# A change to a kernel

A Trainium2 kernel in raw Bass. Each change is traced through the code before it is run; then its result is given, and at the end why.

## The inputs

From the reference program:

~~~python
kernel_name = 'mk_gnn_resnorm_d2_gnn_r64_11d99d'
~~~

The reference program's inputs, by name, type and shape:

~~~text
x: float32 [50000, 256]
src: int32 [25000]
dst: int32 [25000]
edge_weight: float32 [25000]
node_vec: float32 [50000]
L0_gnn_W_mean: float32 [256, 256]
L0_gnn_b_mean: float32 [256]
L0_gnn_W_ego: float32 [256, 128]
L0_gnn_b_ego: float32 [128]
L0_gnn_W_nb: float32 [256, 128]
L0_gnn_b_nb: float32 [128]
L0_gnn_gate_weight: float32 []
L0_gnn_gate_bias: float32 []
L1_gnn_W1: float32 [4, 256, 256]
L1_gnn_b1: float32 [4, 256]
L1_gnn_W2: float32 [4, 256, 64]
L1_gnn_b2: float32 [4, 64]
L1_gnn_A1: float32 [4, 129, 129]
L1_gnn_ab1: float32 [4, 129]
L1_gnn_A2: float32 [4, 129, 1]
L1_gnn_ab2: float32 [4, 1]
~~~

## The kernel

This version passes the check below. Parts that the changes do not touch are left out, as marked.

~~~python
import numpy as np
import concourse.bass as bass
from concourse import mybir
from contextlib import ExitStack
F32, F32R, F16 = mybir.dt.float32, mybir.dt.float32r, mybir.dt.float16
BF16, I32 = mybir.dt.bfloat16, mybir.dt.int32
ALU, ACT = mybir.AluOpType, mybir.ActivationFunctionType
AX = mybir.AxisListType
P, D = 128, 256
HEADS, HID, FEAT = 4, 256, 64
ATT = 2 * FEAT + 1
EPS = 1e-5
HALF = 5
CHUNK = 4
class Steps:
    def __init__(self, eng, sem, base=0):
        self.eng, self.sem, self.base, self.n = eng, sem, base, 0
    def done(self, ins):
        ins.then_inc(self.sem, 1)
        self.n += 1
    def wait(self, back=0):
        self.eng.wait_ge(self.sem, self.base + (self.n - back))
# ... lines 23 to 34 left out
def skewed(eng, n, unroll, stages):
    def step(j, q):
        for fn, lag in stages:
            t = j * unroll + (q - lag)
            if not isinstance(t, int) or 0 <= t < n:
                fn(t, (q - lag) % unroll)
    rounds, left = n // unroll, n % unroll
    for j in range(min(2, rounds)):
        for q in range(unroll):
            step(j, q)
    if rounds > 2:
        with eng.Fori(2, rounds) as j:
            for q in range(unroll):
                step(j, q)
    for q in range(left + max(lag for _, lag in stages)):
        step(rounds, q)
def straight(n, unroll, stages):
    for k in range(n + max(lag for _, lag in stages)):
        for fn, lag in stages:
            if 0 <= k - lag < n:
                fn(k - lag, (k - lag) % unroll)
def after(t, k):
    return not isinstance(t, int) or t >= k
def row1(ap):
    return ap.unsqueeze(0)
def build(nc, x, src, dst, edge_weight, node_vec, W_mean, b_mean, W_ego, b_ego, W_nb, b_nb, gate_weight,
          gate_bias, W1, b1, W2, b2, A1, ab1, A2, ab2, out):
    N, E = x.shape[0], src.shape[0]
    NT = N // P
# ... lines 64 to 66 left out
    ET = EC + 1
# ... lines 68 to 70 left out
    with ExitStack() as ctx:
        def sb(n, s, d=F32):
            return ctx.enter_context(nc.sbuf_tensor(n, s, d))
        def sem(n):
            return ctx.enter_context(nc.semaphore(n))
        part = [ExitStack()]
        def tmp(n, s, d=F32):
            return part[0].enter_context(nc.sbuf_tensor(n, s, d))
# ... lines 79 to 81 left out
        bank = [ctx.enter_context(nc.psum_tensor(f"bank{i}", [P, 512], F32)) for i in range(8)]
        U = D + P
# ... lines 84 to 90 left out
        DIG = 256
        ident = sb("ident", [P, P])
        iota_d = sb("iota_d", [P, DIG], F16)
        iota_p = sb("iota_p", [P, 1])
        below = sb("below", [P, P])
        zero_row = sb("zero_row", [P, U])
        NB = 512
        AB = HEADS * ATT
        bias_all = sb("bias_all", [P, NB])
# ... lines 100 to 105 left out
        eps_c = sb("eps_c", [P, 1])
        b1c = sb("b1c", [P, 2 * HEADS])
# ... lines 108 to 113 left out
        ab2b = sb("ab2b", [P, HEADS])
# ... lines 115 to 120 left out
        head_end = sb("head_end", [P, ET])
        pad_neg = sb("pad_neg", [P, ET])
        head_n = sb("head_n", [P, 4])
# ... lines 124 to 133 stand in the diff
        row_r, row_nb = sb("row_r", [P, NT + 1]), sb("row_nb", [P, NT + 1])
        dig = sb("dig", [P, 2, ET])
        earlier16 = sb("earlier16", [P, P], F16)
        rest16 = sb("rest16", [P, P], F16)
        ones16 = sb("ones16", [P, P], F16)
        one_row = sb("one_row", [P, DIG])
        BASE = 1 << 15
        assert P * ET < BASE
        ident16 = sb("ident16", [P, P], F16)
# ... lines 143 to 153 left out
        CLEARS = 19
# ... lines 155 to 162 left out
        planes_ready, nibbles_counted, spread_ready, counted = (sem(n) for n in (
            "planes_ready nibbles_counted spread_ready counted").split())
        dve1 = sem("dve1")
# ... lines 166 to 172 stand in the diff
            def _(sp):
                n = [0]
                def load(dst_, src_):
                    sp.dma_start(dst_, src_).then_inc(in_sem, 16)
# ... lines 177 to 339 left out
        XB = 3
        X = [tmp(f"X{s}", [P, HALF, D]) for s in range(XB)]
        H = [tmp(f"H{s}", [P, HALF, U]) for s in range(2)]
        XR = 4
# ... lines 344 to 396 left out
        AC = 8
        acc = [tmp(f"acc{q}", [P, D]) for q in range(AC)]
        cn = [tmp(f"cn{q}", [P, U]) for q in range(RS)]
        AR = 4
# ... lines 401 to 416 left out
        NODE, PRODS = (1, 2, 3), (5, 6, 7)
# ... lines 418 to 427 left out
        with nc.Block() as block:
# ... lines 429 to 867 left out
            def _(pe):
                t_ = nc.tensor
                def turn(p):
                    if p:
                        pe.wait_ge(xt_copied, p)
                    for t in range(2 * p, min(2 * p + 2, NT + 1)):
                        h, k = t // HALF, t % HALF
                        if k == 0:
                            pe.wait_ge(x_in[h % XB], (h // XB + 1) * 16)
                        for c in range(2):
                            o = t % 2 * D + c * P
                            ins = t_.transpose(bank[0][:, o:o + P], X[h % XB][:, k, c * P:(c + 1) * P], ident[:, :])
                    ins.then_inc(xt_ready, 1)
# ... lines 881 to 955 left out
                def product_carry():
                    pe.wait_ge(turned_out, PAIRS + 1)
                    for c in range(2):
                        ins = t_.matmul(bank[6][:, 0:384], accT[0][:, 0, c * P:(c + 1) * P], w_nb[:, c, :],
# ... lines 960 to 981 left out
                for b in NODE:
                    ins = t_.matmul(bank[b][:, 0:384], ident[:, :], w_node[:, 0, :], start=True, stop=True)
# ... lines 984 to 989 left out
        US = ET // 2
# ... lines 991 to 993 left out
        u_x = [tmp(f"u_x{s}", [P, 4, D]) for s in range(2)]
        u_st = tmp("u_st", [P, 4, 6])
        u_mv = [tmp(f"u_mv{s}", [P, 4, 2]) for s in range(2)]
# ... lines 997 to 1004 stand in the diff
        w_most, w_least = tmp("w_most", [P, MB]), tmp("w_least", [P, MB])
        w_pow, w_up = tmp("w_pow", [P, MB], I32), tmp("w_up", [P, MB], I32)
        w_down = tmp("w_down", [P, MB])
        w_turned, up_ready, up_rows, rows_read, w1_scaled = (sem(n) for n in (
            "w1_turned w1_up_ready w1_up_rows w1_rows_read w1_scaled").split())
        hidT = [tmp(f"hidT{m}", [P, 512]) for m in range(8)]
# ... lines 1011 to 1016 left out
        h_in = [sem(f"h_in{s}") for s in range(2)]
        last_in, last_done = sem("last_in"), sem("last_done")
        OU, OLEFT = NT // OS, NT % OS
        assert OU == US - 1 and 0 < OLEFT < OS
        att = tmp("att", [P, AB])
        ajunk = tmp("ajunk", [P, AB])
        d_slot = tmp("d_slot", [P, 2, HEADS])
        u_full = sem("u_full")
# ... lines 1025 to 1036 stand in the diff
            @block.gpsimd
            def _(pool):
                g = nc.gpsimd
                def fetch(u, s):
                    if after(u, 2):
# ... lines 1042 to 1066 left out
                skewed(pool, US, 2, [(gate, 1), (fetch, 0)])
            @block.sync
            def _(sp):
                def keep_x(u, s):
# ... lines 1071 to 1076 stand in the diff
                                 feat[s][:, :, :]).then_inc(f_out[s], 16)
                def load_h(u, s):
                    if after(u, 2):
                        sp.wait_ge(o_done, u * OS - OS)
                    if isinstance(u, int) and u == OU:
                        sp.dma_start(h_row[s][:, 0:OLEFT, :], h_main[:, OU * OS:NT, 1, 0:D]).then_inc(h_in[s], 16)
                    else:
                        sp.dma_start(h_row[s][:, :, :], h_main[:, bass.ds(u * OS, OS), 1, 0:D]).then_inc(h_in[s], 16)
                def keep_o(u, s):
                    if isinstance(u, int) and u == OU:
                        sp.wait_ge(o_done, NT)
                        sp.dma_start(o_main[:, OU * OS:NT, :], o_row[s][:, 0:OLEFT, :]).then_inc(o_out[s], 16)
                    else:
# ... lines 1090 to 1096 stand in the diff
                    sp.wait_ge(o_out[s], US // 2 * 16)
                sp.wait_ge(last_done, 1)
                sp.dma_start(out[N - P:N], o_last[:, :]).then_inc(o_out[0], 16)
                sp.wait_ge(o_out[0], US // 2 * 16 + 16)
            @block.scalar
            def _(act):
                a = nc.scalar
                def root(u, s):
                    act.wait_ge(v_mv, u * 4 + 4)
                    a.activation(u_sd[:, :], u_mv[s][:, :, 1], ACT.Sqrt, bias=eps_c[:, 0:1]).then_inc(v_sd, 1)
# ... lines 1107 to 1130 stand in the diff
                    if after(u, 2):
                        act.wait_ge(a_ready, u * 2 - 2)
                        act.wait_ge(f_ready, u * 2 - 2)
                    for h in range(2):
                        a.activation(catT[s][:, k, h, :, :], bank[4 + k][:, h * 2 * P:(h + 1) * 2 * P]
                                     .rearrange("p (b e) -> p b e", b=2), ACT.Identity,
                                     bias=b2c[:, 2 * k + h:2 * k + h + 1]).then_inc(cat_ready, 1)
                def seed(u, b):
# ... lines 1139 to 1147 left out
                def seed_1(u, s):
# ... lines 1149 to 1151 left out
                def relu_2(u, s):
                    relu(u, 2)
                def relu_4(u, s):
                    relu(u, 4)
                def relu_6(u, s):
# ... lines 1157 to 1159 left out
                def features_1(u, s):
                    features(u, s, 1)
                def norm_o(u, s, k):
# ... lines 1163 to 1167 left out
                    if not left or k < OLEFT:
                        t = u * OS + k
                        a.activation(o_row[s][:, k, :], h_row[s][:, k, :], ACT.Identity, bias=row_nb[:, bass.ds(t, 1)],
                                     scale=row_r[:, bass.ds(t, 1)]).then_inc(o_done, 1)
# ... lines 1172 to 1175 left out
                def norm_o_2(u, s):
                    norm_o(u, s, 2)
                def norm_o_3(u, s):
                    norm_o(u, s, 3)
                act.wait_ge(last_in, 16)
# ... lines 1181 to 1189 stand in the diff
                def stat(u, s):
                    dve.wait_ge(u_gated, u + 1)
                    if after(u, 2):
                        dve.wait_ge(v_x, u * 4 - 4)
                    dve.sem_inc(dve_hop, 1)
# ... lines 1195 to 1203 left out
                def scale(u, s):
                    dve.wait_ge(v_sd, u + 1)
                    if after(u, 1):
                        dve.wait_ge(v_x, u * 4)
                    v.reciprocal(u_r[:, :], u_sd[:, :]).then_inc(v_r, 1)
                    dve.wait_ge(v_r, u + 1)
                    v.scalar_tensor_tensor(out=u_nb[:, :], in0=u_mv[s][:, :, 0], scalar=-1.0, in1=u_r[:, :],
# ... lines 1211 to 1224 stand in the diff
                        dve.wait_ge(f_out[s], (u - s) * 8)
                    at = FEAT + 32 * part
                    for e in range(4):
                        ins = v.transpose(feat[s][e * 32:(e + 1) * 32, :, :]
                                          .rearrange("p b (h f) -> p h b f", h=HEADS)[:, :, :, at - FEAT:at - FEAT + 32],
                                          catT[s][at:at + 32, :, :, :, e * 32:(e + 1) * 32]
                                          .rearrange("p k h b e -> p (k h) b e"))
                    ins.then_inc(f_ready, 1)
                def dots(u, s, b):
# ... lines 1234 to 1242 left out
                    for h in range(HEADS):
                        sl = slice(h * ATT, (h + 1) * ATT)
                        v.scalar_tensor_tensor(out=ajunk[:, sl], in0=att[:, sl], scalar=0.0, in1=a2b[:, sl],
                                               op0=ALU.max, op1=ALU.mult, accum_out=d_slot[:, b, h:h + 1])\
# ... lines 1247 to 1255 stand in the diff
                    relu(u, 3)
                def relu_5(u, s):
# ... lines 1258 to 1301 stand in the diff
                    dots(u, s, 1)
                st = Steps(dve, dve1, dve_at[0])
                def scale_w1():
# ... lines 1305 to 1329 left out
                    for i in range(2):
                        sl = slice(i * 512, (i + 1) * 512)
                        for c in range(2):
                            v.tensor_tensor(w1f[:, c, sl], w1f[:, c, sl], bank[i][:, :], ALU.mult)\
                                .then_inc(rows_read, 1)
                    dve.wait_ge(rows_read, 4)
                    st.done(v.tensor_copy(w1h[:, :, :], w1f[:, :, :]))
                    st.wait()
                    st.done(v.tensor_tensor(w1l[:, :, :], w1f[:, :, :], w1h[:, :, :], ALU.subtract))
# ... lines 1339 to 1373 stand in the diff
                def features(u, k):
                    if k == 0:
                        pe.wait_ge(act_hid, u * 4 + 4)
                        pe.wait_ge(dve_hid, u * 4 + 4)
                        if after(u, 1):
                            pe.wait_ge(cat_ready, u * 4)
                    for h in range(2):
                        for c in range(2):
                            m = 2 * (2 * k + h) + c
                            for side in range(2):
                                ins = t_.matmul(bank[4 + k][side * FEAT:(side + 1) * FEAT, h * 2 * P:(h + 1) * 2 * P],
# ... lines 1385 to 1387 left out
                def scores(u, s, b):
                    pe.wait_ge(cat_ready, u * 4 + 4)
                    pe.wait_ge(s_seeded, u * 4 + 2 * b + 2)
                    for k in range(2):
                        for h in range(2):
                            ins = t_.matmul(bank[6 + k][:, h * ATT:(h + 1) * ATT], catT[s][:, k, h, b, :],
# ... lines 1394 to 1406 left out
                def hidden_3_4(u, s):
                    hidden(u, s, 3)
                    hidden(u, s, 4)
                def hidden_5(u, s):
                    hidden(u, s, 5)
                def scores_1(u, s):
                    scores(u, s, 1)
                def hidden_6(u, s):
                    hidden(u, s, 6)
                def hidden_7(u, s):
                    hidden(u, s, 7)
                for k in range(2):
                    ins = t_.matmul(bank[6 + k][:, 0:AB // 2], ident[:, :], ab1b[:, 0:AB // 2], start=True, stop=True)
                ins.then_inc(opened_s, 1)
                for m in range(MB):
                    for c in range(2):
                        o = (2 * m + c) % 4 * P
                        ins = t_.transpose(bank[2 + m // 2][:, o:o + P], w1f[:, c, m * P:(m + 1) * P], ident[:, :])
                ins.then_inc(w_turned, 1)
                pe.wait_ge(up_ready, 1)
                for m in range(MB):
                    o = m % 4 * P
                    ins = t_.transpose(bank[m // 4][:, o:o + P],
# ... lines 1430 to 1493 stand in the diff
                def load(u, s):
                    if u >= RING:
                        sp.wait_ge(z_seeded, u - (RING - 1))
                        sp.wait_ge(val_ready, u - (RING - 1))
                    sp.dma_start(er[s][:, :, :], edge_tab[bass.ds(u * 2, 2)].rearrange("b p d -> p b d"))\
                        .then_inc(er_in[s], 16)
                straight(ET // 2, RING, [(load, 0)])
            @block.gpsimd
# ... lines 1502 to 1507 stand in the diff
                def put(t, q):
                    s = t // 2 % RING
                    pool.wait_ge(zo_ready, t + 1)
                    pool.sem_inc(pool_hop, 1)
                    g.indirect_dma_start(out=out, out_offset=bass.IndirectOffsetOnAxis(idx_s[:, t, 3:4], 0),
                                         in_=zo[s][:, q, :], in_offset=None, bounds_check=last,
# ... lines 1514 to 1516 left out
                g.indirect_dma_start(out=out, out_offset=bass.IndirectOffsetOnAxis(fix_i[:, 1:2], 0),
                                     in_=fix_o[:, :], in_offset=None, bounds_check=last, oob_is_err=False)\
                    .then_inc(fo_out, 16)
                for s in range(RING):
                    pool.wait_ge(zo_out[s], SLOTS[s] * 32 + IN0[s])
                pool.wait_ge(fo_out, 16)
# ... lines 1523 to 1531 stand in the diff
                        act.wait_ge(zo_ready, 2 * (u - RING) + 2)
                    elif u == 0:
                        act.wait_ge(z_opened, 1)
                    a.activation(bank[Z0 + s][:, :].rearrange("p (b d) -> p b d", b=2), er[s][:, :, 0:D], ACT.Copy)\
                        .then_inc(z_seeded, 1)
                def choose(u, s):
                    if after(u, 2):
                        act.wait_ge(head_used, u * 2 - 2)
                    for k in range(2):
# ... lines 1541 to 1549 stand in the diff
                        act.wait_ge(zo_out[s], u // RING * 32 + IN0[s])
                    for k in range(2):
# ... lines 1552 to 1558 stand in the diff
                a.activation(fix_o[:, :], fix_z[:, :], ACT.Identity, bias=fix_s[:, 3:4], scale=fix_s[:, 2:3])\
                    .then_inc(fo_ready, 1)
            @block.vector
            def _(dve):
                v = nc.vector
                st = Steps(dve, dve1, dve_at[0])
# ... lines 1565 to 1611 stand in the diff
                    dve.sem_inc(dve_hop, 1)
                    v.tensor_tensor(val[s][:, :, :].rearrange("p b (h f) -> p b h f", h=HEADS),
                                    er[s][:, :, D:2 * D].rearrange("p b (h f) -> p b h f", h=HEADS),
                                    wgt[:, bass.ds(u * 2, 2), :].unsqueeze(3).to_broadcast([P, 2, HEADS, FEAT]),
                                    ALU.mult).then_inc(val_ready, 1)
                def add(u, s):
                    dve.wait_ge(val_ready, u + 1)
# ... lines 1619 to 1627 left out
                def stat(u, s):
                    dve.wait_ge(z_ready, u + 1)
                    for k in range(2):
                        v.bn_stats(z_st[:, 2 * s + k, :], bank[Z0 + s][:, k * D:(k + 1) * D]).then_inc(zst, 1)
                def aggr(u, s):
                    dve.wait_ge(zst, u * 2 + 2)
# ... lines 1634 to 1639 stand in the diff
                        dve.wait_ge(zo_ready, 2 * (u - RING) + 2)
                    v.reciprocal(z_r[:, 2 * s:2 * s + 2], z_d[:, 2 * s:2 * s + 2]).then_inc(zr, 1)
                def shift(u, s):
                    dve.wait_ge(zr, u + 1)
                    v.scalar_tensor_tensor(out=z_b[:, 2 * s:2 * s + 2], in0=z_mv[:, 2 * s:2 * s + 2, 0], scalar=-1.0,
                                           in1=z_r[:, 2 * s:2 * s + 2], op0=ALU.mult, op1=ALU.mult).then_inc(znb, 1)
                def finish(u, s):
                    if u == ET // 2 - 1:
                        dve.wait_ge(agg_ready, ET)
                        v.tensor_tensor(tail[:, :].rearrange("p (h f) -> p h f", h=HEADS),
# ... lines 1650 to 1658 stand in the diff
                                        bank[0][:, 0:D].rearrange("p (h f) -> p h f", h=HEADS),
                                        fix_w[:, 2, :].unsqueeze(2).to_broadcast([P, HEADS, FEAT]), ALU.mult))
                st.wait()
                st.done(v.tensor_scalar(fix_w[:, 0, :], fix_w[:, 0, :], 1e-10, None, ALU.add))
# ... lines 1663 to 1678 left out
                st.done(v.reciprocal(fix_s[:, 2:3], fix_s[:, 1:2]))
                st.wait()
                v.scalar_tensor_tensor(out=fix_s[:, 3:4], in0=fix_mv[:, 0:1], scalar=-1.0, in1=fix_s[:, 2:3],
                                       op0=ALU.mult, op1=ALU.mult).then_inc(fnb, 1)
            @block.tensor
# ... lines 1684 to 1691 stand in the diff
                    pe.wait_ge(agg_ready, u * 2 + 2)
                    t_.matmul(bank[Z0 + s][:, :], ident[:, :], agg[s][:, :, :].rearrange("p b d -> p (b d)"),
                              start=False, stop=True, skip_group_check=True).then_inc(z_ready, 1)
                def heads(u, s):
                    for k in range(2):
                        pe.wait_ge(pick_ready, u * 2 + (k + 1))
# ... lines 1698 to 1729 left out
~~~

## The check

Each version is built for the chip and then run in the instruction-level simulator with its race detector on. The run must end, and the outputs must be finite and agree with the reference within bounds. A version can fail by a data race, a semaphore race, a deadlock, NaN or inf, wrong values, a read of memory that it has not written, or a refusal by the build. The simulator fills memory that was never written with NaN and refuses most reads of bytes that still belong to an earlier tile.

## Change 1, to the kernel above

~~~diff
--- before.py
+++ after.py
@@ -124,10 +124,6 @@
         fix_i = sb("fix_i", [P, 4], I32)
         earlier_same = sb("earlier_same", [P, P])
         score = sb("score", [P, ET, HEADS])
-        mx = sb("mx", [P, 2, HEADS])
-        mx_row = sb("mx_row", [P, 1])
-        mx_less = sb("mx_less", [P, HEADS])
-        table_try = sb("table_try", [P, 1])
         wgt = sb("wgt", [P, ET, HEADS])
         nv = sb("nv", [P, NT + 1])
         gates = sb("gates", [P, NT + 1, 3])
@@ -166,7 +162,7 @@
         dve_at = [0]
         act1 = sem("act1")
         act_hop = sem("act_hop")
-        pool_hop, dve_hop = sem("pool_hop"), sem("dve_hop")
+        pool_hop, dve_hop, sp_hop = sem("pool_hop"), sem("dve_hop"), sem("sp_hop")
         pc = [0]
         with nc.Block() as block:
             @block.sync
@@ -997,8 +993,11 @@
         u_sd = tmp("u_sd", [P, 4])
         u_r = tmp("u_r", [P, 4])
         u_nb = tmp("u_nb", [P, 4])
-        xh = [tmp(f"xh{s}", [P, 2, 512], F16) for s in range(2)]
-        xl = [tmp(f"xl{s}", [P, 2, 512], F16) for s in range(2)]
+        eh = [tmp(f"eh{s}", [P, 4 * D], F16) for s in range(2)]
+        el = tmp("el", [P, 4 * D], F16)
+        xh = [tmp(f"xh{s}", [P, 8, P], F16) for s in range(2)]
+        xl = [tmp(f"xl{s}", [P, 8, P], F16) for s in range(2)]
+        HB = (2, 3, 0, 1)
         MB = 2 * HEADS
         X_UP = float(1 << 11)
         TOP = 13
@@ -1025,12 +1024,10 @@
         u_in = [sem(f"u_in{s}") for s in range(2)]
         u_scaled, u_gated, u_sum = sem("u_scaled"), sem("u_gated"), sem("u_sum")
         opened_s, s_seeded = sem("scores_opened"), sem("scores_seeded")
-        names = ("v_stat v_mv v_sd v_r v_nb v_x t_ready t_high t_low w1_ready act_hid dve_hid w2_ready "
+        names = ("v_stat v_mv v_sd v_r v_nb v_x t_high t_low h_turned l_turned w1_ready act_hid dve_hid w2_ready "
                  "cat_ready f_ready a_ready at_read dots_done sc_done").split()
-        (v_stat, v_mv, v_sd, v_r, v_nb, v_x, t_ready, t_high, t_low, w1_ready, act_hid, dve_hid, w2_ready,
+        (v_stat, v_mv, v_sd, v_r, v_nb, v_x, t_high, t_low, h_turned, l_turned, w1_ready, act_hid, dve_hid, w2_ready,
          cat_ready, f_ready, a_ready, at_read, dots_done, sc_done) = (sem(n) for n in names)
-        mx_ready, mx_turned, mx_found, mx_spread = (sem(n) for n in (
-            "mx_ready mx_turned mx_found mx_spread").split())
         x_out = [sem(f"x_out{s}") for s in range(2)]
         f_out = [sem(f"f_out{s}") for s in range(2)]
         with nc.Block() as block:
@@ -1071,6 +1068,18 @@
                     sp.wait_ge(v_x, u * 4 + 4)
                     sp.dma_start(edge_tab[bass.ds(u * 2, 2), :, 0:D].rearrange("b p d -> p b d"),
                                  u_x[s][:, 0:2, :]).then_inc(x_out[s], 16)
+                def turn_h(u, s):
+                    sp.wait_ge(t_high, u + 1)
+                    if after(u, 2):
+                        sp.wait_ge(w1_ready, u * 8 - 8)
+                    sp.sem_inc(sp_hop, 1)
+                    sp.dma_start_transpose(xh[s][:, :, :], eh[s][:, :]).then_inc(h_turned, 16)
+                def turn_l(u, s):
+                    sp.wait_ge(t_low, u + 1)
+                    if after(u, 2):
+                        sp.wait_ge(w1_ready, u * 8 - 8)
+                    sp.sem_inc(sp_hop, 1)
+                    sp.dma_start_transpose(xl[s][:, :, :], el[:, :]).then_inc(l_turned, 16)
                 def keep_f(u, s):
                     sp.wait_ge(f_ready, u * 2 + 2)
                     sp.dma_start(edge_tab[bass.ds(u * 2, 2), :, D:2 * D].rearrange("b p d -> p b d"),
@@ -1090,7 +1099,7 @@
                         sp.wait_ge(o_done, u * OS + OS)
                         sp.dma_start(o_main[:, bass.ds(u * OS, OS), :], o_row[s][:, :, :]).then_inc(o_out[s], 16)
                 sp.dma_start(h_last[:, :], hc_tab[N - P:N, 1, 0:D]).then_inc(last_in, 16)
-                skewed(sp, US, 2, [(keep_f, 4), (keep_o, 4), (keep_x, 0), (load_h, 2)])
+                skewed(sp, US, 2, [(keep_o, 4), (turn_l, 1), (keep_f, 4), (keep_x, 0), (turn_h, 0), (load_h, 2)])
                 for s in range(2):
                     sp.wait_ge(x_out[s], US // 2 * 16)
                     sp.wait_ge(f_out[s], US // 2 * 16)
@@ -1107,24 +1116,24 @@
                 def norm(u, s):
                     act.wait_ge(v_nb, u + 1)
                     if after(u, 2):
-                        act.wait_ge(t_ready, u - 1)
+                        act.wait_ge(t_low, u - 1)
                         act.wait_ge(x_out[s], (u - s) * 8)
                     for k in range(4):
                         a.activation(u_x[s][:, k, :], u_h[s][:, k, :], ACT.Identity, bias=u_nb[:, k:k + 1],
                                      scale=u_r[:, k:k + 1]).then_inc(v_x, 1)
                 def high(u, s):
-                    act.wait_ge(t_ready, u + 1)
+                    act.wait_ge(v_x, u * 4 + 4)
                     if after(u, 2):
-                        act.wait_ge(w1_ready, u * 8 - 8)
-                    for c in range(2):
-                        a.activation(xh[s][:, c, :], bank[c][:, :], ACT.Copy, scale=X_UP).then_inc(t_high, 1)
+                        act.wait_ge(h_turned, u * 16 - 16)
+                    a.activation(eh[s][:, :], u_x[s][:, :, :].rearrange("p k d -> p (k d)"), ACT.Copy, scale=X_UP)\
+                        .then_inc(t_high, 1)
                 def relu(u, m):
                     act.wait_ge(w1_ready, u * 8 + (m + 1))
                     if m == 0 and isinstance(u, int) and u == 0:
                         act.wait_ge(w1_scaled, 1)
                     if m == 0 and after(u, 1):
                         act.wait_ge(w2_ready, u * 2)
-                    a.activation(hidT[m][:, :], bank[2 + m % 2][:, :], ACT.Relu, bias=b1c[:, m:m + 1])\
+                    a.activation(hidT[m][:, :], bank[HB[m % 4]][:, :], ACT.Relu, bias=b1c[:, m:m + 1])\
                         .then_inc(act_hid, 1)
                 def features(u, s, k):
                     act.wait_ge(w2_ready, u * 2 + (k + 1))
@@ -1181,9 +1190,8 @@
                 a.activation(o_last[:, :], h_last[:, :], ACT.Identity, bias=row_nb[:, NT:NT + 1],
                              scale=row_r[:, NT:NT + 1]).then_inc(last_done, 1)
                 skewed(act, US, 2, [(norm_o_0, 3), (norm_o_1, 3), (seed_0, 3), (features_0, 3), (relu_0, 2),
-                                    (features_1, 3), (root, 0), (relu_2, 2), (norm, 0), (relu_4, 2), (norm_o_2, 3),
-                                    (seed_1, 3), (high, 1), (norm_o_3, 3), (relu_6, 2)])
-                a.activation(table_try[:, :], zero_row[:, 0:1], ACT.Exp)
+                                    (features_1, 3), (root, 0), (relu_2, 2), (norm, 0), (relu_4, 2), (high, 0),
+                                    (norm_o_2, 3), (seed_1, 3), (norm_o_3, 3), (relu_6, 2)])
             @block.vector
             def _(dve):
                 v = nc.vector
@@ -1211,14 +1219,15 @@
                                            op0=ALU.mult, op1=ALU.mult).then_inc(v_nb, 1)
                 def relu(u, m):
                     dve.wait_ge(w1_ready, u * 8 + (m + 1))
-                    v.tensor_scalar(hidT[m][:, :], bank[2 + m % 2][:, :], b1c[:, m:m + 1], 0.0, ALU.add, ALU.max)\
+                    v.tensor_scalar(hidT[m][:, :], bank[HB[m % 4]][:, :], b1c[:, m:m + 1], 0.0, ALU.add, ALU.max)\
                         .then_inc(dve_hid, 1)
                 def low(u, s):
-                    for c in range(2):
-                        dve.wait_ge(t_high, u * 2 + (c + 1))
-                        v.scalar_tensor_tensor(out=xl[s][:, c, :], in0=bank[c][:, :], scalar=X_UP,
-                                               in1=xh[s][:, c, :], op0=ALU.mult, op1=ALU.subtract)\
-                            .then_inc(t_low, 1)
+                    dve.wait_ge(t_high, u + 1)
+                    if after(u, 1):
+                        dve.wait_ge(l_turned, u * 16)
+                    v.scalar_tensor_tensor(out=el[:, :], in0=u_x[s][:, :, :].rearrange("p k d -> p (k d)"),
+                                           scalar=X_UP, in1=eh[s][:, :], op0=ALU.mult, op1=ALU.subtract)\
+                        .then_inc(t_low, 1)
                 def turn_feat(u, s, part):
                     dve.wait_ge(cat_ready, u * 4 + 4)
                     if after(u, 2) and part == 0:
@@ -1247,9 +1256,7 @@
                             .then_inc(dots_done, 1)
                     if b:
                         dve.wait_ge(dots_done, u * 8 + 8)
-                        v.tensor_tensor(score[:, bass.ds(u * 2, 2), :], d_slot[:, :, :],
-                                        ab2b[:, :].unsqueeze(1).to_broadcast([P, 2, HEADS]), ALU.add)\
-                            .then_inc(sc_done, 1)
+                        v.tensor_copy(score[:, bass.ds(u * 2, 2), :], d_slot[:, :, :]).then_inc(sc_done, 1)
                 def relu_1(u, s):
                     relu(u, 1)
                 def relu_3(u, s):
@@ -1258,44 +1265,10 @@
                     relu(u, 5)
                 def relu_7(u, s):
                     relu(u, 7)
-                def last(u):
-                    return isinstance(u, int) and u == US - 1
                 def feat_0(u, s):
                     turn_feat(u, s, 0)
                 def feat_1(u, s):
-                    if not last(u):
-                        turn_feat(u, s, 1)
-                def last_feat(u, s):
-                    if last(u):
-                        turn_feat(u, s, 1)
-                MANY = ET - 8
-                def leak(lo, hi):
-                    dve.wait_ge(sc_done, hi // 2)
-                    st.done(v.scalar_tensor_tensor(out=score[:, lo:hi, :], in0=score[:, lo:hi, :], scalar=0.2,
-                                                   in1=score[:, lo:hi, :], op0=ALU.mult, op1=ALU.max))
-                def mask(lo, hi):
-                    st.wait()
-                    st.done(v.tensor_tensor(score[:, lo:hi, :], score[:, lo:hi, :], pad_neg[:, lo:hi].unsqueeze(2)
-                                            .to_broadcast([P, hi - lo, HEADS]), ALU.add))
-                def most(lo, hi, k):
-                    st.wait()
-                    st.done(v.tensor_reduce(mx[:, k, :], score[:, lo:hi, :].rearrange("p t h -> p h t"), AX.X,
-                                            ALU.max))
-                def most_so_far(u, s):
-                    if isinstance(u, int) and u >= US - 3:
-                        {US - 3: lambda: leak(0, MANY), US - 2: lambda: mask(0, MANY),
-                         US - 1: lambda: most(0, MANY, 0)}[u]()
-                def most_of_all():
-                    leak(MANY, ET)
-                    mask(MANY, ET)
-                    most(MANY, ET, 1)
-                    st.wait()
-                    v.tensor_tensor(mx[:, 0, :], mx[:, 0, :], mx[:, 1, :], ALU.max).then_inc(mx_ready, 1)
-                    dve.wait_ge(mx_turned, 1)
-                    v.tensor_reduce(mx_row[0:HEADS, :], bank[0][0:HEADS, 0:P], AX.X, ALU.max).then_inc(mx_found, 1)
-                    dve.wait_ge(mx_spread, 1)
-                    st.done(v.tensor_scalar(mx_less[:, :], bank[1][:, 0:HEADS], -1.0, None, ALU.mult))
-                    st.wait()
+                    turn_feat(u, s, 1)
                 def dots_0(u, s):
                     dots(u, s, 0)
                 def dots_1(u, s):
@@ -1339,35 +1312,26 @@
                     st.wait()
                     dve.sem_inc(w1_scaled, 1)
                 scale_w1()
-                skewed(dve, US, 2, [(stat, 0), (feat_1, 4), (relu_1, 2), (scale, 0), (most_so_far, 3), (feat_0, 3),
-                                    (relu_3, 2), (dots_0, 3), (last_feat, 3), (relu_5, 2), (low, 1), (dots_1, 3), (relu_7, 2)])
-                most_of_all()
+                skewed(dve, US, 2, [(stat, 0), (low, 1), (feat_1, 4), (relu_1, 2), (scale, 0), (feat_0, 3), (relu_3, 2),
+                                    (dots_0, 3), (relu_5, 2), (dots_1, 3), (relu_7, 2)])
                 dve_at[0] = st.base + st.n
             @block.tensor
             def _(pe):
                 t_ = nc.tensor
-                def turn(u, s):
-                    pe.wait_ge(v_x, u * 4 + 4)
-                    if after(u, 1):
-                        pe.wait_ge(t_low, u * 2)
-                    else:
-                        pe.wait_ge(rows_read, 4)
-                    for c in range(2):
-                        for k in range(4):
-                            ins = t_.transpose(bank[c][:, k * P:(k + 1) * P], u_x[s][:, k, c * P:(c + 1) * P],
-                                               ident[:, :])
-                    ins.then_inc(t_ready, 1)
                 def hidden(u, s, m):
                     if m == 0:
-                        pe.wait_ge(t_low, u * 2 + 2)
+                        pe.wait_ge(h_turned, u * 16 + 16)
                         if isinstance(u, int) and u == 0:
                             pe.wait_ge(w1_scaled, 1)
-                    if m > 1 or after(u, 1):
-                        pe.wait_ge(act_hid if m % 2 == 0 else dve_hid, u * 4 + m // 2)
+                    if m > 3 or after(u, 1):
+                        pe.wait_ge(act_hid if m % 2 == 0 else dve_hid, u * 4 + (m // 2 - 1))
                     n = 0
                     for w, xx in ((w1h, xh), (w1l, xh), (w1h, xl)):
+                        if m == 0 and xx is xl:
+                            pe.wait_ge(l_turned, u * 16 + 16)
                         for c in range(2):
-                            ins = t_.matmul(bank[2 + m % 2][:, :], w[:, c, m * P:(m + 1) * P], xx[s][:, c, :],
+                            ins = t_.matmul(bank[HB[m % 4]][:, :], w[:, c, m * P:(m + 1) * P],
+                                            xx[s][:, :, :].rearrange("p (k c) e -> p c k e", c=2)[:, c, :, :],
                                             start=n == 0, stop=n == 5)
                             n += 1
                     ins.then_inc(w1_ready, 1)
@@ -1430,64 +1394,44 @@
                                        w_up[:, m:m + 1].bitcast(F32).to_broadcast([P, P]), ident[:, :])
                 ins.then_inc(up_rows, 1)
                 skewed(pe, US, 2, [(hidden_0, 1), (features_0_1, 2), (hidden_1, 1), (hidden_2, 1), (scores_0, 2),
-                                   (hidden_3_4, 1), (turn, 0), (hidden_5, 1), (scores_1, 2), (hidden_6, 1),
-                                   (hidden_7, 1)])
-                pe.wait_ge(mx_ready, 1)
-                t_.transpose(bank[0][0:HEADS, 0:P], mx[:, 0, :], ident[:, :]).then_inc(mx_turned, 1)
-                pe.wait_ge(mx_found, 1)
-                t_.transpose(bank[1][:, 0:HEADS], mx_row[0:HEADS, 0:1].to_broadcast([HEADS, P]),
-                             ident[0:HEADS, 0:HEADS]).then_inc(mx_spread, 1)
+                                   (hidden_3_4, 1), (hidden_5, 1), (scores_1, 2), (hidden_6, 1), (hidden_7, 1)])
         give_back()
         RING = 6
         SLOTS = [len(range(s, ET // 2, RING)) for s in range(RING)]
         LASTS = (ET // 2 - 1) % RING
         Z0 = 2
+        raw = tmp("raw", [P, ET, HEADS])
         w_sum = tmp("w_sum", [P, ET, HEADS])
         back = tmp("back", [P, ET, HEADS])
         goes_back = tmp("goes_back", [P, ET])
         stops_back = tmp("stops_back", [P, ET])
         tail = tmp("tail", [P, D])
         w_end = tmp("w_end", [P, HEADS, ET])
-        WEIGHTS = (0, 12, 24, 40, 64, 96, 140, ET)
+        mx = tmp("mx", [P, HEADS])
+        mxa = tmp("mxa", [P, HEADS])
         er = [tmp(f"er{s}", [P, 2, 2 * D]) for s in range(RING)]
         val = [tmp(f"val{s}", [P, 2, D]) for s in range(RING)]
         agg = [tmp(f"agg{s}", [P, 2, D]) for s in range(RING)]
         zo = [tmp(f"zo{s}", [P, 2, D]) for s in range(RING)]
         pick = [tmp(f"pick{b}", [P, P]) for b in range(4)]
         z_st, z_mv = tmp("z_st", [P, 2 * RING, 6]), tmp("z_mv", [P, 2 * RING, 2])
-        z_d, z_r, z_b = (tmp(n, [P, 2 * RING]) for n in ("z_d", "z_r", "z_b"))
+        z_v, z_d, z_r, z_b = (tmp(n, [P, 2 * RING]) for n in ("z_v", "z_d", "z_r", "z_b"))
         fix_e, fix_z, fix_o = tmp("fix_e", [P, 2 * D]), tmp("fix_z", [P, D]), tmp("fix_o", [P, D])
         fix_st, fix_mv, fix_s = tmp("fix_st", [P, 6]), tmp("fix_mv", [P, 2]), tmp("fix_s", [P, 4])
         fix_w = tmp("fix_w", [P, 3, HEADS])
         fix_row = tmp("fix_row", [P, 1])
         fix_at = tmp("fix_at", [P, 1], I32)
-        (w_ready, den_ready, val_ready, agg_ready, pick_ready, head_used,
-         tail_ready, z_ready, zst, zmv, zsd, zr, znb, zo_ready, fix_x_in, at_ready, sums_ready,
+        (mx_ready, mxa_ready, sub_done, w_ready, den_ready, val_ready, agg_ready, pick_ready, head_used,
+         tail_ready, z_ready, zst, zmv, zvar, zsd, zr, znb, zo_ready, fix_x_in, at_ready, sums_ready,
          fvar, fsd, fnb, fo_ready, fo_out) = (sem(n) for n in (
-             "w_ready w_den_ready val_ready agg_ready pick_ready head_used "
-             "tail_ready z_ready z_stat z_aggr z_sd z_r z_nb zo_ready fix_x_in fix_at_ready sums_ready "
+             "mx_ready mxa_ready sub_done w_ready w_den_ready val_ready agg_ready pick_ready head_used "
+             "tail_ready z_ready z_stat z_aggr z_var z_sd z_r z_nb zo_ready fix_x_in fix_at_ready sums_ready "
              "fix_var fix_sd fix_nb fix_o_ready fix_o_out").split())
         er_in = [sem(f"er_in{s}") for s in range(RING)]
         z_opened, z_seeded = sem("z_opened"), sem("z_seeded")
         zo_out = cn_out[0:RING]
         IN0 = [(len(range(2 * q, ET, RS)) + len(range(2 * q + 1, ET, RS))) * 16 for q in range(RING)]
         pair_rows = edge_tab.rearrange("b p d -> (b p) d")
-        def ahead(t):
-            return -1 if t < RING else 0
-        def stat_lag(t):
-            return 1 if t < 8 else 2
-        def scale_lag(t):
-            return 2 if t < 8 else 3
-        def norm_lag(t):
-            return 2 if t < 8 else 3 if t < 40 else 4
-        def at_once(t):
-            return 0
-        def staged(n, ring, stages):
-            for k in range(-1, n + 5):
-                for fn, lag in stages:
-                    for t in range(max(0, k - 5), min(n, k + 2)):
-                        if t + lag(t) == k:
-                            fn(t, t % ring)
         with nc.Block() as block:
             @block.sync
             def _(sp):
@@ -1502,6 +1446,8 @@
             def _(pool):
                 g = nc.gpsimd
                 last = pool.to_reg(N - 1)
+                pool.wait_ge(mx_ready, 1)
+                g.partition_all_reduce(mxa[:, :], mx[:, :], P, bass.bass_isa.ReduceOp.max).then_inc(mxa_ready, 1)
                 pool.wait_ge(at_ready, 1)
                 g.indirect_dma_start(out=fix_e[:, :], out_offset=None, in_=pair_rows,
                                      in_offset=bass.IndirectOffsetOnAxis(fix_at[:, :], 0)).then_inc(fix_x_in, 16)
@@ -1523,9 +1469,8 @@
             @block.scalar
             def _(act):
                 a = nc.scalar
-                for h in range(HEADS):
-                    a.activation(wgt[:, :, h], score[:, :, h], ACT.Exp, bias=mx_less[:, h:h + 1]).then_inc(w_ready, 1)
-                a.activation(table_try[:, :], zero_row[:, 0:1], ACT.Sqrt)
+                act.wait_ge(sub_done, 1)
+                a.activation(wgt[:, :, :], raw[:, :, :], ACT.Exp).then_inc(w_ready, 1)
                 def seed(u, s):
                     act.wait_ge(er_in[s], u // RING * 16 + 16)
                     if u >= RING:
@@ -1541,9 +1486,8 @@
                         a.activation(pick[u % 2 * 2 + k][:, :], ident[:, :], ACT.Copy,
                                      scale=head_end[:, bass.ds(u * 2 + k, 1)]).then_inc(pick_ready, 1)
                 def root(u, s):
-                    act.wait_ge(zmv, 2 * u + 2)
-                    a.activation(z_d[:, 2 * s:2 * s + 2], z_mv[:, 2 * s:2 * s + 2, 1], ACT.Sqrt, bias=eps_c[:, 0:1])\
-                        .then_inc(zsd, 1)
+                    act.wait_ge(zvar, u + 1)
+                    a.activation(z_d[:, 2 * s:2 * s + 2], z_v[:, 2 * s:2 * s + 2], ACT.Sqrt).then_inc(zsd, 1)
                 def norm(u, s):
                     act.wait_ge(znb, u + 1)
                     if u >= RING:
@@ -1552,7 +1496,7 @@
                         q = 2 * s + k
                         a.activation(zo[s][:, k, :], bank[Z0 + s][:, k * D:(k + 1) * D], ACT.Identity,
                                      bias=z_b[:, q:q + 1], scale=z_r[:, q:q + 1]).then_inc(zo_ready, 1)
-                staged(ET // 2, RING, [(root, stat_lag), (seed, ahead), (choose, ahead), (norm, norm_lag)])
+                straight(ET // 2, RING, [(root, 3), (seed, 0), (choose, 0), (norm, 5)])
                 act.wait_ge(fvar, 1)
                 a.activation(fix_s[:, 1:2], fix_s[:, 0:1], ACT.Sqrt).then_inc(fsd, 1)
                 act.wait_ge(fnb, 1)
@@ -1565,47 +1509,48 @@
                 st.done(v.memset(goes_back[:, 0:1], 0.0))
                 st.done(v.tensor_copy(goes_back[:, 1:ET], same[:, ET - 1:0:-1]))
                 st.done(v.tensor_scalar(fix_row[:, :], head_n[:, 0:1], 1.0, 1.0, ALU.max, ALU.subtract))
+                for h in range(HEADS):
+                    st.done(v.tensor_scalar(score[:, :, h], score[:, :, h], ab2b[:, h:h + 1], None, ALU.add))
                 st.wait()
                 st.done(v.scalar_tensor_tensor(out=fix_at[:, :], in0=fix_row[:, :], scalar=float(P),
                                                in1=iota_p[:, :], op0=ALU.mult, op1=ALU.add))
+                st.done(v.scalar_tensor_tensor(out=raw[:, :, :], in0=score[:, :, :], scalar=0.2,
+                                               in1=score[:, :, :], op0=ALU.mult, op1=ALU.max))
                 st.done(v.tensor_scalar(stops_back[:, :], goes_back[:, :], -1.0, 1.0, ALU.mult, ALU.add))
                 st.wait()
                 dve.sem_inc(at_ready, 1)
+                st.done(v.tensor_tensor(raw[:, :, :], raw[:, :, :],
+                                        pad_neg[:, :].unsqueeze(2).to_broadcast([P, ET, HEADS]), ALU.add))
+                st.wait()
+                v.tensor_reduce(mx[:, :], raw[:, :, :].rearrange("p t h -> p h t"), AX.X, ALU.max)\
+                    .then_inc(mx_ready, 1)
+                dve.wait_ge(mxa_ready, 1)
                 for h in range(HEADS):
-                    dve.wait_ge(w_ready, h + 1)
+                    ins = v.tensor_scalar(raw[:, :, h], raw[:, :, h], mxa[:, h:h + 1], 0.0, ALU.subtract, ALU.min)
+                ins.then_inc(sub_done, 1)
+                dve.wait_ge(w_ready, 1)
+                for h in range(HEADS):
                     st.done(v.tensor_tensor_scan(w_sum[:, :, h], same[:, :], wgt[:, :, h], 0.0, ALU.mult, ALU.add))
                 st.wait()
                 st.done(v.tensor_tensor(back[:, :, :], w_sum[:, ::-1, :],
                                         stops_back[:, :].unsqueeze(2).to_broadcast([P, ET, HEADS]), ALU.mult))
-                st.done(v.memset(agg[RING - 1][:, 1, :], 0.0))
+                st.done(v.tensor_tensor(w_end[:, :, :], w_sum[:, :, :].rearrange("p t h -> p h t"),
+                                        head_end[:, :].unsqueeze(1).to_broadcast([P, HEADS, ET]), ALU.mult))
                 st.wait()
                 for h in range(HEADS):
                     st.done(v.tensor_tensor_scan(back[:, :, h], goes_back[:, :], back[:, :, h], 0.0, ALU.mult, ALU.add))
-                st.wait()
-                def divide(u, s):
-                    for lo, hi in zip(WEIGHTS, WEIGHTS[1:]):
-                        if 2 * u == max(lo - 2, 0):
-                            run = back[:, ET - hi:ET - lo, :]
-                            st.done(v.tensor_scalar(run, run, 1e-10, None, ALU.add))
-                            st.wait()
-                            st.done(v.reciprocal(run, run))
-                            st.wait()
-                            v.tensor_tensor(wgt[:, lo:hi, :], wgt[:, lo:hi, :], run[:, ::-1, :], ALU.mult)\
-                                .then_inc(den_ready, 1)
-                def head_totals(u, s):
-                    if u == 50:
-                        st.done(v.tensor_tensor(w_end[:, :, :], w_sum[:, :, :].rearrange("p t h -> p h t"),
-                                                head_end[:, :].unsqueeze(1).to_broadcast([P, HEADS, ET]), ALU.mult))
-                    if u == 56:
-                        st.wait()
-                        st.done(v.tensor_reduce(fix_w[:, 0, :], w_end[:, :, :], AX.X, ALU.add))
-                    if u == 62:
-                        st.wait()
-                        st.done(v.tensor_scalar(fix_w[:, 1, :], w_sum[:, ET - 1, :], 1e-10, None, ALU.add))
-                        st.done(v.tensor_scalar(fix_w[:, 2, :], fix_w[:, 0, :], 1e-10, None, ALU.add))
-                        st.wait()
+                st.done(v.tensor_reduce(fix_w[:, 0, :], w_end[:, :, :], AX.X, ALU.add))
+                st.done(v.memset(agg[RING - 1][:, 1, :], 0.0))
+                st.wait()
+                st.done(v.tensor_scalar(back[:, :, :], back[:, :, :], 1e-10, None, ALU.add))
+                st.done(v.tensor_scalar(fix_w[:, 1, :], w_sum[:, ET - 1, :], 1e-10, None, ALU.add))
+                st.done(v.tensor_scalar(fix_w[:, 2, :], fix_w[:, 0, :], 1e-10, None, ALU.add))
+                st.wait()
+                st.done(v.reciprocal(back[:, :, :], back[:, :, :]))
+                st.wait()
+                v.tensor_tensor(wgt[:, :, :], wgt[:, :, :], back[:, ::-1, :], ALU.mult).then_inc(den_ready, 1)
+                dve.wait_ge(den_ready, 1)
                 def weigh(u, s):
-                    dve.wait_ge(den_ready, len([lo for lo in WEIGHTS[:-1] if lo <= 2 * u]))
                     dve.wait_ge(er_in[s], u // RING * 16 + 16)
                     if u >= RING:
                         dve.wait_ge(agg_ready, 2 * (u - RING) + 2)
@@ -1634,6 +1579,10 @@
                     dve.sem_inc(dve_hop, 1)
                     for k in range(2):
                         v.bn_aggr(z_mv[:, 2 * s + k, :], z_st[:, 2 * s + k, :]).then_inc(zmv, 1)
+                def variance(u, s):
+                    dve.wait_ge(zmv, u * 2 + 2)
+                    v.tensor_scalar(z_v[:, 2 * s:2 * s + 2], z_mv[:, 2 * s:2 * s + 2, 1], EPS, None, ALU.add)\
+                        .then_inc(zvar, 1)
                 def scale(u, s):
                     dve.wait_ge(zsd, u + 1)
                     if u >= RING:
@@ -1650,9 +1599,8 @@
                                         agg[LASTS][:, 1, :].rearrange("p (h f) -> p h f", h=HEADS),
                                         fix_w[:, 1, :].unsqueeze(2).to_broadcast([P, HEADS, FEAT]), ALU.mult)\
                             .then_inc(tail_ready, 1)
-                staged(ET // 2, RING, [(divide, at_once), (stat, stat_lag), (weigh, at_once), (aggr, stat_lag),
-                                       (scale, scale_lag), (add, at_once), (finish, at_once), (shift, scale_lag),
-                                       (head_totals, at_once)])
+                straight(ET // 2, RING, [(stat, 3), (weigh, 0), (aggr, 3), (scale, 4), (add, 0), (finish, 0), (variance, 3),
+                                         (shift, 4)])
                 dve.wait_ge(sums_ready, 1)
                 st.done(v.tensor_tensor(fix_w[:, 0, :], bank[1][:, D:D + HEADS], fix_w[:, 0, :], ALU.add))
                 st.done(v.tensor_tensor(fix_z[:, :].rearrange("p (h f) -> p h f", h=HEADS),
@@ -1684,8 +1632,7 @@
             def _(pe):
                 t_ = nc.tensor
                 for s in range(RING):
-                    ins = t_.matmul(bank[Z0 + s][:, :], ident16[:, :],
-                                    iota_d[:, :].unsqueeze(1).to_broadcast([P, 2, DIG]), start=True, stop=True)
+                    ins = t_.matmul(bank[Z0 + s][:, :], ident[:, :], bias_all[:, :], start=True, stop=True)
                 ins.then_inc(z_opened, 1)
                 def join(u, s):
                     pe.wait_ge(z_seeded, u + 1)
~~~

### Trace

1. Hunks in diff order:
   - mx, mx_row, mx_less and table_try leave the permanent set.
   - sp_hop is added.
   - eh[2] and el, each [P, 1024] F16, are added. xh and xl become [P, 8, P]. HB = (2, 3, 0, 1).
   - Semaphores t_ready and mx_* go. h_turned and l_turned come, one of each.
   - SP gains turn_h and turn_l with a new stage order.
   - ACT high writes eh from u_x. DVE low writes el.
   - Relus read bank[HB[m % 4]].
   - dots copies d_slot without ab2b.
   - The running maximum goes, and PE turn goes.
   - hidden has new waits and a rearranged operand.
   - The last part gains raw, mx, mxa, z_v, a GpSimd all-reduce, one Exp over all heads, an unsplit division, a variance step and `straight` schedules.
   - The bank openers use ident and bias_all.

2. Layout. eh holds columns (k d), and d splits into c and e, so column block j = 2k + c. The transpose of [128, 1024] fills xh[q, j, p]. `"p (k c) e -> p c k e"` at c selects blocks c, 2+c, 4+c, 6+c: four blocks of 128, 512 columns in edge order k. That matches the old operand. F16 is 2 bytes, 128 partitions is a multiple of 16, the destination is SBUF and the issuer is SP. These satisfy the DMA transpose limits in the Trainium skill's DMA page. All transposes come from SP, so the two-stream corruption does not apply.

3. Banks 0 to 3. hidden m uses HB[m % 4], whose previous user is m-4. Required for even m: act_hid >= 4u + m/2 - 1. Code: `u * 4 + (m // 2 - 1)`. For m=4, u=0 that is 1 (relu_0). For m=0, u=1 it is 3 (relu_4 of u=0). For m=7 it is dve_hid >= 4u+2, relu_3. The first trip is held by w1_scaled, which follows `dve.wait_ge(rows_read, 4)`. No bank is shared early.

4. Buffers under the turn, u_x and el first. norm(u) waits `t_low, u - 1`, so low(u-2) has read u_x[s] and eh[s]. x_out[s] covers the store. el is single: low(u) waits l_turned >= 16u, so turn_l(0..u-1) have read it. turn_h(u) waits w1_ready >= 8u-8, meaning hidden 0..u-2 are finished, and xh[s] is free. turn_l has the same wait for xl[s]. These hold provided that the DMA counts mean what they claim.

5. Does l_turned's count mean that? turn_l(u) is issued after t_low >= u+1. low(u) came after l_turned >= 16u, which is every earlier turn_l in full. Only one such DMA is ever in flight, so the count is exact.

6. Does h_turned's count mean that? turn_h(u) is issued after t_high >= u+1, and high(u) waits only `h_turned, u * 16 - 16`, for u >= 2.
   - u=0: t_high=1, and turn_h(0) is issued.
   - u=1: high(1) waits v_x >= 8 only. SP waits t_low >= 1 for turn_l(0), v_x >= 8 for keep_x(1) and t_high >= 2. It then issues turn_h(1). None of these requires h_turned >= 16.

   Other routes could supply it. norm(1) depends on scale(1), which at step 1 has no relu before it because the relu lag is 2. low(0) depends on t_high, not h_turned. PE's hidden_0(0) waits h_turned >= 16, but nothing before turn_h(1) waits for hidden(0). So turn_h(0) and turn_h(1) may be in flight together on one semaphore.

7. Middle trip, u=10. turn_h(10) waits w1_ready >= 72, so hidden(0..8) are done, and with them turn_h(0..8). turn_h(9) is not covered. high(10) waits h_turned >= 144, nine DMAs. turn_l(9) needs t_low >= 10, and low(9) needs t_high >= 10 and l_turned >= 144. None of these waits names turn_h(9). Meanwhile hidden_0(9) waits `h_turned, u * 16 + 16` = 160. By these waits alone that value could be made of part of turn_h(9)'s 16 and part of turn_h(10)'s; ACT's wait for load_h(7), which SP issues behind turn_h(9), ahead of high(10) is not among them. The last trip's waits have the same form, without a successor.

8. Is issue order on SP enough? The Trainium skill's DMA page says that completion is not FIFO per issuing engine, and that two DMAs in flight sharing one semaphore let a wait pass before the earlier has landed. It asks for one semaphore per in-flight slot. The printed kernel does so for x_out[s], f_out[s], er_in[s] and o_out[s]; h_turned alone lacks both the slot split and a serialising wait. If this wait is met wrongly, PE reads xh[s] before it lands, a consequence of the same fault.

9. Deadlock. SP step q: turn_l(q-1) needs low(q-1), early in DVE step q after stat(q). turn_h(q) needs hidden_7(q-2), which needs relu_3(q-2) on DVE after scale(q), whose root(q) precedes norm on ACT. scores_1(q-3) needs seed_1(q-3), which follows high(q), and high(q) does not need turn_h(q). keep_f(q-4) needs feat_1(q-4), after low(q-1). No cycle appears in the printed lines.

10. Last part:
    - score gets ab2b, then st.wait, then raw. mx reduces after the masked raw is waited for. GpSimd waits mx_ready and DVE waits mxa_ready.
    - sub_done is on the last of four FIFO DVE operations, and Exp follows it.
    - back, w_end and fix_w each have an st.wait before their reads. The full division ends in den_ready, which is waited.
    - mx and mxa are SBUF, which is legal for GpSimd.

11. Variance. variance(u) runs at step u+3, root(u) waits zvar u+1, and scale(u) at u+4 waits zsd. z_v's slot returns at u+9. norm(u-6) sits at ACT step u-1, ahead of seed(u) at u. scale(u) waits that norm too. EPS is added once, since root drops its bias. bias_all's writer is in left-out lines; ACT seeds overwrite the opened banks anyway.

12. Space. The middle part grows by 3 * 2048 = 6144 bytes per partition. The total cannot be formed from the printed lines.

13. Weighing. Values, banks and cycles hold. The one opening is h_turned: waits at 16(u+1) that two unordered DMAs can meet together. It is a possibility over schedules, not a certain overlap in time, so a detector that treats one queue's DMAs as ordered, or sees no overlap, would let it through. A build refusal over space or the transpose's shape is a smaller risk. The forecast is a semaphore race on h_turned.

Verdict before the run: it fails with a semaphore race (chance of passing: 40 in 100).

### Result

The version failed with a semaphore race.

~~~text
SemaphoreRace: SP (I-19005) increments semaphore 206:h_turned from 16 to 32 and is not ordered after PE (I-20161)'s wait for it >= 16, which can be met by SP (I-18997) (incremented it to 16) and also by this update: on hardware the wait may pass after either.
~~~

## Trying a fix

Step 6 found it: SP I-18997 is turn_h(0), which takes 206:h_turned to 16; SP I-19005 is turn_h(1), 16 to 32; PE I-20161 is hidden_0(0)'s wait. turn_h must itself await all earlier turns; l_turned already has this through low, and no semaphore is added.

~~~diff
--- before.py
+++ after.py
@@ -1071,4 +1071,6 @@
                 def turn_h(u, s):
                     sp.wait_ge(t_high, u + 1)
+                    if after(u, 1):
+                        sp.wait_ge(h_turned, u * 16)
                     if after(u, 2):
                         sp.wait_ge(w1_ready, u * 8 - 8)
~~~

turn_h(u) now issues only after h_turned reaches 16u, so each increment follows every increment that hidden_0(u - 1) counts, and one transpose at most is in flight on it. An earlier turn never needs a later one, so no cycle arises. No bytes or semaphores are added. The remaining risk is a fault that the race hid, most likely in the last part or its left-out lines; a pass is likelier. Chance of passing: 82 in 100.

The patched version passed the check.

The run confirms that `sp.wait_ge(h_turned, u * 16)` is enough for the whole check, so no further fault showed; the patched version was not run on a chip. The patch cures the fault by order. It gives up the overlap of `turn_h(u - 1)` with `turn_h(u)` in the first steps, and SP, being in order, also holds `load_h` behind that wait. `l_turned` needs no mending.

## Why change 1 failed

An increment that a wait did not count is safe if it is ordered after the wait, or after the increments that the wait counted. The checker's message applies this rule, and the Trainium skill's DMA page gives its ground: a DMA's engines finish independently. Before the change `t_ready` kept it, since PE's next `turn` waited for `low`, which followed the waits of `high`. By that page a chip is exposed too: PE could read `xh[s]` before it has all landed (not run).

The trace in hindsight. The forecast was right, and for the right cause. Step 6 decided it by listing the waits ahead of `turn_h(1)`; step 7 looked at u=10, where 144 and 160 both recount correctly, and step 5's clearing of `l_turned` is borne out, since the patched version leaves that semaphore alone and passes. Step 8's "h_turned alone" goes beyond the print, since the waits on `in_sem` are left out. Step 12's 6144 bytes recounts, and the pass shows that the space and the transpose shapes were accepted. The result answers step 13's doubt about the detector as far as this case goes: issue from one queue did not keep it from reporting the pair. Steps 2, 3, 9 and 10 agree with the pass, as the patch leaves layout, banks and the last part as they were.

To carry over. When an on-chip step becomes a double-buffered DMA, check for each wait on its semaphore that the next DMA incrementing it is issued only after that wait or after every DMA that the wait counts has landed; where the waits before it cover only DMAs up to u-2, add a wait for the DMA of u-1 or use one semaphore per slot.
